# A change to a kernel

A Trainium2 kernel in raw Bass. Each change is traced through the code before it is run; then its result is given, and at the end why.

## The inputs

From the reference program:

~~~python
kernel_name = 'mk_adj_preln_d2_adj_r2_d7995d'
_drawn_inputs = setup_inputs
def setup_inputs(seed: int=0):
    np.random.seed(seed)
    _w = jnp.asarray
    def _rec_inputs():
        import jax
        import jax.numpy as jnp
        _gk = jax.random.key(seed)
        x = -0.0005207 + 1.001 * jax.random.normal(jax.random.fold_in(_gk, 1), (4096, 256), jnp.float32)
        _w = (1.0 + jnp.arange(4096, dtype=jnp.float32)) ** (-0.5)
        _w = _w / _w.mean()
        _pij = jnp.clip(0.00195312 * _w[:, None] * _w[None, :], 0.0, 1.0)
        _a = jax.random.uniform(jax.random.fold_in(_gk, 2), (4096, 4096)) < _pij
        _af = _a.astype(jnp.float32)
        adj = _af
        return (x, adj)
    x, adj = _rec_inputs()
    def _L0_gnn_setup():
        import jax, jax.numpy as jnp
        import numpy as np
        ALPHA = 0.2
        NEG_INF = -1000000000000.0
        key = jax.random.key(seed)
        k1, k2, k3, k4, k5 = jax.random.split(key, 5)
        N, F = (2048, 256)
        inp = jax.random.normal(k1, (N, F), dtype=jnp.float32)
        adj = jax.random.randint(k2, (N, N), 0, 2).astype(jnp.float32)
        W = jax.random.normal(k3, (F, F), dtype=jnp.float32) * (1.414 / np.sqrt(F))
        a = jax.random.normal(k4, (2 * F, 1), dtype=jnp.float32) * 0.05
        wtrans = jax.random.normal(k5, (2 * F, F), dtype=jnp.float32) * (1.414 / np.sqrt(1.5 * F))
        return {'inp': inp, 'adj': adj, 'W': W, 'a': a, 'wtrans': wtrans}
    _L0_gnn_all = _L0_gnn_setup()
    _L0_gnn_in = {k: v for k, v in _L0_gnn_all.items() if k in ('W', 'a', 'wtrans')}
    del _L0_gnn_all
    def _L1_gnn_setup():
        import jax, jax.numpy as jnp
        import numpy as np
        N = 4096
        D = 256
        L = 2
        NEG_SLOPE = 0.01
        def _gat_layer(x, W, adj):
            proj = x @ W
            Wh, Ws = jnp.split(proj, 2, axis=-1)
            scores = Wh @ Ws.T
            a = jax.nn.softmax(scores, axis=-1) * adj
            out = a @ Wh
            out = out + x
            return jax.nn.leaky_relu(out, NEG_SLOPE)
        key = jax.random.key(seed)
        k1, k2, k3 = jax.random.split(key, 3)
        inputs = jax.random.normal(k1, (N, D), dtype=jnp.float32)
        adj = jax.random.randint(k2, (N, N), 0, 2).astype(jnp.float32)
        W_stack = jax.random.normal(k3, (L, D, 2 * D), dtype=jnp.float32) * (1.0 / np.sqrt(D))
        return {'inputs': inputs, 'adj': adj, 'W_stack': W_stack}
    _L1_gnn_all = _L1_gnn_setup()
    _L1_gnn_in = {k: v for k, v in _L1_gnn_all.items() if k in ('W_stack',)}
    del _L1_gnn_all
    return {'x': x, 'adj': adj, 'L0_gnn_W': _L0_gnn_in['W'], 'L0_gnn_a': _L0_gnn_in['a'], 'L0_gnn_wtrans': _L0_gnn_in['wtrans'], 'L1_gnn_W_stack': _L1_gnn_in['W_stack']}
def setup_inputs(seed=0):
    import zlib
    import numpy as np
    out = dict(_drawn_inputs(seed))
    spreads = {}
    factors = {'L1_gnn_W_stack': 4.747}
    for name, (base, spread) in spreads.items():
        noise = np.random.default_rng([zlib.crc32(name.encode()), seed]).standard_normal(out[name].shape)
        drawn = base * np.exp(spread * noise) if base else spread * noise
        out[name] = jnp.asarray(drawn.astype(out[name].dtype))
    for name, factor in factors.items():
        out[name] = (out[name] * factor).astype(out[name].dtype)
    return out
~~~

## The kernel

This version passes the check below. Parts that the changes do not touch are left out, as marked.

~~~python
from contextlib import ExitStack
import concourse.bass as bass
from concourse import mybir
F32 = mybir.dt.float32
F32R = mybir.dt.float32r
ALU = mybir.AluOpType
ACT = mybir.ActivationFunctionType
AX = mybir.AxisListType.X
P = 128
BANK = 512
EPS = 1e-5
SLOPE_0 = 0.2
SLOPE_1 = 0.01
PENALTY = -1e30
LOWEST = -3e38
class Memory:
    def __init__(self, nc, ctx, phase):
        self.nc, self.ctx, self.phase = nc, ctx, phase
    def sbuf(self, name, shape, dtype=F32):
        return self.ctx.enter_context(self.nc.sbuf_tensor(f"{self.phase}_{name}", shape, dtype))
    def psum(self, name, shape):
        return self.ctx.enter_context(self.nc.psum_tensor(f"{self.phase}_{name}", shape, F32))
    def sem(self, name):
        return self.ctx.enter_context(self.nc.semaphore(f"{self.phase}_{name}"))
def wait(eng, sem, count):
    if not isinstance(count, int) or count > 0:
        eng.wait_ge(sem, count)
def in_register(eng, count):
    return count if isinstance(count, int) else eng.to_reg(count)
def pairs_of_tiles(eng, tiles, peel_last, step):
# ... lines 31 to 35 left out
    for t in range(tiles - peel_last, tiles):
        step(t, t % 2, t)
def identity_matrix(pool, ident, zeroed, made):
    pool.memset(ident[:], 0.0).then_inc(zeroed, 1)
    pool.wait_ge(zeroed, 1)
    pool.affine_select(out=ident[:], in_=ident[:], compare_op=ALU.not_equal, fill=1.0, base=0,
                       pattern=[[-1, P]], channel_multiplier=1).then_inc(made, 1)
def three_products(pe, out, lhs, rhs, first, last):
    (lhs_hi, lhs_lo), (rhs_hi, rhs_lo) = lhs, rhs
    pe.matmul(out, lhs_hi, rhs_hi, start=first, stop=False)
    pe.matmul(out, lhs_hi, rhs_lo, start=False, stop=False)
    return pe.matmul(out, lhs_lo, rhs_hi, start=False, stop=last)
class LayerNorm:
    def __init__(self, mem, tiles, width):
# ... lines 50 to 61 left out
        self.normed = mem.sem("normed")
    def statistics(self, dve, row, t):
        dve.bn_stats(self.stats[:, bass.ds(t, 1), :].rearrange("p a s -> p (a s)"), row).then_inc(self.stats_ready, 1)
    def join(self, dve, part, k):
        s, mean, var, diff = self.stats, self.mean[:, part], self.var[:, part], self.diff[:, part]
        dve.wait_ge(self.stats_ready, part.stop)
        dve.tensor_tensor(mean, s[:, part, 1], s[:, part, 4], ALU.add).then_inc(self.join_step, 1)
        dve.tensor_tensor(diff, s[:, part, 1], s[:, part, 4], ALU.subtract).then_inc(self.join_step, 1)
        dve.tensor_tensor(var, s[:, part, 2], s[:, part, 5], ALU.add).then_inc(self.join_step, 1)
        dve.wait_ge(self.join_step, 6 * k + 3)
        dve.tensor_scalar(mean, mean, 0.5, None, ALU.mult).then_inc(self.join_step, 1)
        dve.tensor_tensor(diff, diff, diff, ALU.mult).then_inc(self.join_step, 1)
        dve.tensor_scalar(var, var, 1.0 / self.width, EPS, ALU.mult, ALU.add).then_inc(self.join_step, 1)
        dve.wait_ge(self.join_step, 6 * k + 6)
        dve.scalar_tensor_tensor(out=var, in0=diff, scalar=0.25, in1=var, op0=ALU.mult,
                                 op1=ALU.add).then_inc(self.variance_ready, 1)
    def deviation(self, act, part, k):
        act.wait_ge(self.variance_ready, k + 1)
        act.activation(self.var[:, part], self.var[:, part], ACT.Sqrt).then_inc(self.deviation_ready, 1)
    def affine(self, dve, part, k):
        dve.wait_ge(self.deviation_ready, k + 1)
        dve.reciprocal(self.scale[:, part], self.var[:, part]).then_inc(self.affine_step, 1)
        dve.wait_ge(self.affine_step, 2 * k + 1)
        dve.scalar_tensor_tensor(out=self.shift[:, part], in0=self.mean[:, part], scalar=-1.0,
                                 in1=self.scale[:, part], op0=ALU.mult, op1=ALU.mult).then_inc(self.affine_step, 1)
    def apply(self, act, row, t):
        act.activation(row, row, ACT.Relu, bias=self.shift[:, bass.ds(t, 1)],
                       scale=self.scale[:, bass.ds(t, 1)]).then_inc(self.normed, 1)
def first_block(nc, x, adj, W, a, wtrans, x1_dram, x1_norm):
    N, D = x.shape
    T = N // P
    KT = D // P
    PIECE = 1024
    PIECES = N // PIECE
    GROUPS = N // BANK
    TURNS = BANK // P
    RING = 4
    with ExitStack() as ctx:
        keep = Memory(nc, ctx, "l0")
        h_hi = keep.sbuf("h_hi", [P, T, D], F32R)
        h_lo = keep.sbuf("h_lo", [P, T, D], F32R)
        r_row = keep.sbuf("r_row", [P, N])
        r_row_low = keep.sbuf("r_row_low", [P, N])
        s_high = keep.sbuf("s_high", [P, T])
        ident = keep.sbuf("ident", [P, P])
        wt_hi = keep.sbuf("wt_hi", [P, 2 * KT, D], F32R)
        wt_lo = keep.sbuf("wt_lo", [P, 2 * KT, D], F32R)
        with ExitStack() as inner:
            mem = Memory(nc, inner, "l0a")
            norm = LayerNorm(mem, T, D)
            rows = mem.sbuf("rows", [P, T, D])
            w_in = mem.sbuf("w_in", [P, KT, D])
            w_turned = mem.sbuf("w_turned", [P, KT, D])
            a_in = mem.sbuf("a_in", [P, 2 * KT])
            a_wide = mem.sbuf("a_wide", [P, 2 * KT, P])
            u_row = mem.sbuf("u_row", [P, 2, D])
            ones = mem.sbuf("ones", [P, P])
            wt_in = mem.sbuf("wt_in", [P, 2 * KT, D])
            junk = mem.sbuf("junk", [P, 2, D])
            r_col = mem.sbuf("r_col", [P, T])
            diag = mem.sbuf("diag", [P, 2, TURNS, P])
            turned = mem.psum("turned", [P, KT, D])
            u_psum = mem.psum("u_psum", [P, 2, D])
            r_psum = mem.psum("r_psum", [P, 2, BANK])
            PARTS = 4
            parts = [slice(k * T // PARTS, (k + 1) * T // PARTS) for k in range(PARTS)]
            rows_in = [mem.sem(f"rows_in{k}") for k in range(PARTS)]
            weights_in = mem.sem("weights_in")
            zeroed = mem.sem("zeroed")
            ident_made = mem.sem("ident_made")
            ones_made = mem.sem("ones_made")
            w_turns = mem.sem("w_turns")
            w_copied = mem.sem("w_copied")
            a_spread = mem.sem("a_spread")
            u_ready = mem.sem("u_ready")
            u_copied = mem.sem("u_copied")
            dots_done = mem.sem("dots_done")
            h_hi_made = mem.sem("h_hi_made")
            diag_made = mem.sem("diag_made")
            r_ready = mem.sem("r_ready")
            r_copied = mem.sem("r_copied")
            r_low_copied = mem.sem("r_low_copied")
            wt_hi_made = mem.sem("wt_hi_made")
            with nc.Block() as block:
                @block.sync
                def _(sp):
                    tiled = x.rearrange("(t p) d -> p t d", p=P)
                    for k, part in enumerate(parts):
                        sp.dma_start(rows[:, part, :], tiled[:, part, :]).then_inc(rows_in[k], 16)
                @block.gpsimd
                def _(pool):
                    pool.memset(ones[:], 1.0).then_inc(ones_made, 1)
                    identity_matrix(pool, ident, zeroed, ident_made)
                    pool.wait_ge(weights_in, 48)
                    pool.tensor_copy(wt_hi[:], wt_in[:]).then_inc(wt_hi_made, 1)
                    pool.wait_ge(wt_hi_made, 1)
                    pool.tensor_tensor(wt_lo[:], wt_in[:], wt_hi[:].bitcast(F32), ALU.subtract)
                    for k, part in enumerate(parts):
                        pool.wait_ge(h_hi_made, k + 1)
                        pool.tensor_tensor(h_lo[:, part, :], rows[:, part, :], h_hi[:, part, :].bitcast(F32),
                                           ALU.subtract)
                @block.scalar
                def _(act):
                    act.dma_start(w_in[:], W.rearrange("(k p) n -> p k n", p=P)).then_inc(weights_in, 16)
                    act.dma_start(a_in[:], a.rearrange("(k p) o -> p (k o)", p=P),
                                  allow_slow_non_contiguous=True).then_inc(weights_in, 16)
                    act.dma_start(wt_in[:], wtrans.rearrange("(k p) n -> p k n", p=P)).then_inc(weights_in, 16)
                    def norm_part(k):
                        norm.deviation(act, parts[k], k)
                        act.wait_ge(norm.affine_step, 2 * k + 2)
                        with act.Fori(parts[k].start, parts[k].stop) as t:
                            norm.apply(act, rows[:, bass.ds(t, 1), :].rearrange("p a d -> p (a d)"), t)
                        act.wait_ge(norm.normed, parts[k].stop)
                        act.copy(h_hi[:, parts[k], :], rows[:, parts[k], :]).then_inc(h_hi_made, 1)
                    def diagonals(g):
                        act.wait_ge(dots_done, 2 * TURNS * (g + 1))
                        wait(act, r_ready, g - 1)
                        for k in range(TURNS):
                            act.mul(diag[:, g % 2, k, :], ident[:], r_col[:, g * TURNS + k:g * TURNS + k + 1]
                                    ).then_inc(diag_made, 1)
                    def spread(g):
                        act.wait_ge(r_ready, g + 1)
                        act.copy(r_row[:, g * BANK:(g + 1) * BANK], r_psum[:, g % 2, :]).then_inc(r_copied, 1)
                    act.wait_ge(ident_made, 1)
                    per_part = GROUPS // PARTS
                    for k in range(PARTS + 2):
                        if k < PARTS:
                            norm_part(k)
                        if k >= 2:
                            for g in range((k - 2) * per_part, (k - 1) * per_part):
                                diagonals(g)
                                if g >= 1:
                                    spread(g - 1)
                    spread(GROUPS - 1)
                @block.vector
                def _(dve):
                    dve.wait_ge(weights_in, 48)
                    dve.wait_ge(ones_made, 1)
                    for k in range(2 * KT):
                        dve.tensor_scalar(a_wide[:, k, :], ones[:], a_in[:, k:k + 1],
                                          1.0 - SLOPE_0 if k < KT else 1.0, ALU.mult, ALU.mult
                                          ).then_inc(a_spread, 1)
                    dve.wait_ge(w_turns, 1)
                    dve.tensor_copy(w_turned[:], turned[:]).then_inc(w_copied, 1)
                    def dots(t):
                        row = rows[:, bass.ds(t, 1), :].rearrange("p a d -> p (a d)")
                        dve.wait_ge(norm.normed, t + 1)
                        wait(dve, dots_done, 2 * t)
                        for k, col in ((0, s_high), (1, r_col)):
                            dve.scalar_tensor_tensor(
                                out=junk[:, k, :], in0=row, scalar=1.0, in1=u_row[:, k, :], op0=ALU.mult,
                                op1=ALU.mult, accum_out=col[:, bass.ds(t, 1)]).then_inc(dots_done, 1)
                    def low_row(g):
                        cols = slice(g * BANK, (g + 1) * BANK)
                        dve.wait_ge(r_copied, g + 1)
                        dve.tensor_scalar(r_row_low[:, cols], r_row[:, cols], SLOPE_0, None, ALU.mult)
                    per_part = GROUPS // PARTS
                    for k in range(PARTS + 2):
                        if k < PARTS:
                            dve.wait_ge(rows_in[k], 16)
                            with dve.Fori(parts[k].start, parts[k].stop) as t:
                                norm.statistics(dve, rows[:, bass.ds(t, 1), :].rearrange("p a d -> p (a d)"), t)
                            norm.join(dve, parts[k], k)
                        if 1 <= k <= PARTS:
                            norm.affine(dve, parts[k - 1], k - 1)
                        if k == 1:
                            dve.wait_ge(u_ready, 1)
                            dve.tensor_copy(u_row[:], u_psum[:]).then_inc(u_copied, 1)
                            dve.wait_ge(u_copied, 1)
                        if k >= 2:
                            first = parts[k - 2].start
                            if first == 0:
                                dots(0)
                            with dve.Fori(max(first, 1), parts[k - 2].stop) as t:
                                dots(t)
                    for g in range(GROUPS):
                        low_row(g)
                @block.tensor
                def _(pe):
                    pe.wait_ge(ident_made, 1)
                    pe.wait_ge(weights_in, 48)
                    for k in range(KT):
                        for m in range(KT):
                            last = pe.transpose(turned[:, m, k * P:(k + 1) * P], w_in[:, k, m * P:(m + 1) * P],
                                                ident[:])
                    last.then_inc(w_turns, 1)
                    pe.wait_ge(w_copied, 1)
                    pe.wait_ge(a_spread, 2 * KT)
                    for half in range(2):
                        for k in range(KT):
                            last = pe.matmul(u_psum[:, half, :], a_wide[:, half * KT + k, :], w_turned[:, k, :],
                                             start=(k == 0), stop=(k == KT - 1))
                    last.then_inc(u_ready, 1)
                    for g in range(GROUPS):
                        pe.wait_ge(diag_made, TURNS * (g + 1))
                        wait(pe, r_copied, g - 1)
                        pe.matmul(r_psum[:, g % 2, :], ones[:], diag[:, g % 2, :, :].rearrange("p k n -> p (k n)"),
                                  start=True, stop=True).then_inc(r_ready, 1)
        with ExitStack() as inner:
            mem = Memory(nc, inner, "l0b")
            adj_pieces = mem.sbuf("adj_pieces", [P, PIECES, PIECE])
            score = mem.sbuf("score", [P, PIECE])
            pos = mem.sbuf("pos", [P, N])
            neg = mem.sbuf("neg", [P, 2, N])
# ... lines 266 to 279 left out
            acc = mem.psum("acc", [P, 2, BANK])
            means_psum = mem.psum("means_psum", [P, BANK])
            new_psum = mem.psum("new_psum", [P, BANK])
            adj_in = [mem.sem(f"adj_in{q}") for q in range(PIECES)]
            penalty_ready = mem.sem("penalty_ready")
            score_ready = mem.sem("score_ready")
            pos_masked = mem.sem("pos_masked")
            neg_masked = mem.sem("neg_masked")
# ... lines 288 to 307 left out
            LAG = 3
            G2 = 2 * GROUPS
            with nc.Block() as block:
                @block.sync
                def _(sp):
                    def load(t, q, free):
                        if free is not None:
                            wait(sp, neg_masked, free)
                        sp.dma_start(adj_pieces[:, q, :], adj[bass.ds(t * P, P), q * PIECE:(q + 1) * PIECE]
                                     ).then_inc(adj_in[q], 16)
                    for q in range(PIECES):
                        load(0, q, None)
                    for q in range(PIECES):
                        load(1, q, q + 1)
                    def step(t, u, known):
                        if known is None or known < T - 2:
                            for q in range(PIECES):
                                load(t + 2, q, PIECES * (t + 1) + q + 1)
                        wait(sp, x1_ready, t)
                        sp.dma_start(x_in[:], x[bass.ds(t * P, P), :]).then_inc(x_in_sem, 16)
                        if known != 0:
                            store(t - 1, 1 - u)
                    def store(t, u):
                        sp.dma_start(x1_dram[bass.ds(t * P, P), :], x1[:, u, :]).then_inc(x1_out[u], 16)
                    pairs_of_tiles(sp, T, 2, step)
                    sp.wait_ge(x1_ready, T)
                    store(T - 1, (T - 1) % 2)
                    for u in range(2):
                        sp.wait_ge(x1_out[u], 16 * (T // 2))
                @block.gpsimd
                def _(pool):
                    with pool.Fori(16, 16 * T + 16, 16) as arrived:
                        for q in range(PIECES):
                            pool.wait_ge(adj_in[q], 16)
                            pool.wait_ge(adj_in[q], arrived)
                            pool.tensor_scalar(adj_pieces[:, q, :], adj_pieces[:, q, :], 0.0, PENALTY,
                                               ALU.is_le, ALU.mult).then_inc(penalty_ready, 1)
                @block.scalar
                def _(act):
                    def exponential(t, q, sign, u):
# ... lines 348 to 351 left out
                        act.activation(piece, piece, ACT.Exp, bias=neg_max[:, u, sign:sign + 1],
                                       accum_out=sum_parts[:, u, sign, q:q + 1]).then_inc(done, 1)
                    def split(t, s):
                        n = G2 * t + s
                        act.wait_ge(turns, n + 1)
                        wait(act, products, n - RING + 1)
                        act.copy(turned_hi[:, s % RING, :], turn_psum[:, s % RING, :]).then_inc(hi_ready, 1)
                    def mean_rows(t, sign):
                        act.wait_ge(inverse_ready, t + 1)
                        wait(act, means_turned, t)
                        act.wait_ge(products, G2 * t + GROUPS * (sign + 1))
                        act.mul(means[:, sign, :], acc[:, sign, 0:D], inverse[:, sign:sign + 1]
                                ).then_inc(means_ready, 1)
                    def means_high(t):
                        act.wait_ge(means_turned, t + 1)
                        act.copy(means_hi[:], means_psum[:]).then_inc(means_hi_ready, 1)
                    def exp_low(t):
                        act.wait_ge(new_ready, t + 1)
                        wait(act, elu_ready, t)
                        act.activation(low[:], new_psum[:, 0:D], ACT.Relu, scale=-1.0).then_inc(low_ready, 1)
                        act.wait_ge(low_ready, t + 1)
# ... lines 373 to 398 left out
                def _(dve):
                    def masked(t, k, u, known_prep=None):
                        q, kind = divmod(k, 3)
                        cols = slice(q * PIECE, (q + 1) * PIECE)
                        if kind == 0:
                            if q == 0:
                                wait(dve, neg_max_ready, t)
                            wait(dve, turns, G2 * (t - 1) + 2 * q + 2)
                            dve.wait_ge(penalty_ready, PIECES * t + q + 1)
                            wait(dve, neg_masked, PIECES * t + q)
                            dve.scalar_tensor_tensor(
                                out=score[:], in0=r_row[:, cols], scalar=s_high[:, bass.ds(t, 1)],
                                in1=r_row_low[:, cols], op0=ALU.add, op1=ALU.max).then_inc(score_ready, 1)
                        elif kind == 1:
                            dve.wait_ge(score_ready, 1)
# ... lines 414 to 417 left out
                        else:
                            dve.tensor_tensor_reduce(neg[:, u, cols], adj_pieces[:, q, :], score[:], 1.0, LOWEST,
                                                     ALU.subtract, ALU.max, max_parts[:, 1, q:q + 1]
                                                     ).then_inc(neg_masked, 1)
                    def maxima(t, u):
                        dve.wait_ge(neg_masked, PIECES * (t + 1))
                        dve.tensor_reduce(neg_max[:, u, :], max_parts[:], AX, ALU.max, negate=True
                                          ).then_inc(neg_max_ready, 1)
# ... lines 426 to 431 left out
                    def totals(t, u):
                        dve.wait_ge(pos_exp, PIECES * (t + 1))
                        dve.wait_ge(neg_exp, PIECES * (t + 1))
                        wait(dve, means_ready, 2 * t)
                        for sign in range(2):
                            dve.tensor_reduce(total[:, sign:sign + 1], sum_parts[:, u, sign, :], AX, ALU.add,
# ... lines 438 to 444 left out
                    def finish_elu(t, u):
# ... lines 446 to 448 left out
                        dve.scalar_tensor_tensor(out=x1[:, u, :], in0=new_psum[:, 0:D], scalar=0.0, in1=low[:],
                                                 op0=ALU.max, op1=ALU.add).then_inc(elu_ready, 1)
                        dve.wait_ge(elu_ready, t + 1)
                        dve.wait_ge(x_in_sem, 16 * t + 16)
# ... lines 453 to 477 left out
                def _(pe):
                    def turn(t, s, u):
                        n = G2 * t + s
                        sign, g = divmod(s, GROUPS)
                        rows, done = ((pos, pos_exp), (neg[:, u, :], neg_exp))[sign]
                        pe.wait_ge(done, PIECES * t + g * BANK // PIECE + 1)
                        wait(pe, lo_ready, n - RING + 1)
                        for k in range(TURNS):
                            col = g * BANK + k * P
                            last = pe.transpose(turn_psum[:, s % RING, k * P:(k + 1) * P], rows[:, col:col + P],
                                                ident[:])
                        last.then_inc(turns, 1)
                    def weigh(t, s):
                        n = G2 * t + s
                        sign, g = divmod(s, GROUPS)
                        pe.wait_ge(hi_ready, n + 1)
                        pe.wait_ge(lo_ready, n + 1)
                        if g == 0:
                            wait(pe, means_ready, 2 * (t - 1) + sign + 1)
                        for k in range(TURNS):
                            j = g * TURNS + k
                            cols = slice(k * P, (k + 1) * P)
                            last = three_products(
                                pe, acc[:, sign, 0:D],
                                (turned_hi[:, s % RING, cols], turned_lo[:, s % RING, cols]),
                                (h_hi[:, j, :], h_lo[:, j, :]), j == 0, j == T - 1)
                        last.then_inc(products, 1)
                    def turn_means(t):
                        pe.wait_ge(means_ready, 2 * t + 2)
                        wait(pe, means_lo_ready, t)
                        for k in range(2 * KT):
                            last = pe.transpose(means_psum[:, k * P:(k + 1) * P],
                                                means[:, k // KT, (k % KT) * P:(k % KT + 1) * P], ident[:])
                        last.then_inc(means_turned, 1)
                    def project_means(t):
                        pe.wait_ge(means_lo_ready, t + 1)
                        wait(pe, elu_ready, t)
                        for k in range(2 * KT):
                            cols = slice(k * P, (k + 1) * P)
                            last = three_products(pe, new_psum[:, 0:D], (means_hi[:, cols], means_lo[:, cols]),
                                                  (wt_hi[:, k, :], wt_lo[:, k, :]), k == 0, k == 2 * KT - 1)
                        last.then_inc(new_ready, 1)
                    def step(t, u, known):
                        for s in range(G2):
                            turn(t, s, u)
                            if s >= LAG:
                                weigh(t, s - LAG)
                            elif known != 0:
                                weigh(t - 1, G2 - LAG + s)
                            if known != 0:
                                if s == 5:
                                    turn_means(t - 1)
                                if s == 7:
                                    project_means(t - 1)
                    pairs_of_tiles(pe, T, 2, step)
                    for s in range(G2 - LAG, G2):
                        weigh(T - 1, s)
                    turn_means(T - 1)
                    project_means(T - 1)
def attention_layer(nc, name, v, norm, W, adj, wh_dram, residual, result):
    N, D = v.shape
    T = N // P
    KT = D // P
    PIECE = 1024
    PIECES = N // PIECE
    GROUPS = N // BANK
    TURNS = BANK // P
    RING = 4
    SCORE_BANKS = 4
    TURN_BANKS = 2
    QUADS = T // TURNS
    with ExitStack() as ctx:
        keep = Memory(nc, ctx, name)
        ident = keep.sbuf("ident", [P, P])
# ... lines 552 to 555 left out
        with ExitStack() as inner:
# ... lines 557 to 564 left out
            OUTS = 2 * KT + TURNS * D // BANK
# ... lines 566 to 568 left out
            ident_made = mem.sem("ident_made")
            w_in_sem = mem.sem("w_in_sem")
# ... lines 571 to 606 left out
            def ring(o, u):
                return (OUTS * u + o) % RING
            with nc.Block() as block:
                @block.sync
                def _(sp):
                    sp.dma_start(w_in[:], W.rearrange("(k p) n -> p k n", p=P)).then_inc(w_in_sem, 16)
                    def load(c, u):
                        turned, stored = in_register(sp, c - 1), in_register(sp, 8 * (c - u))
                        wait(sp, v_turned, turned)
                        if norm is not None:
                            wait(sp, v_out[u], stored)
                        sp.dma_start(rows[:, u, :, :], by_tile[:, bass.ds(c * TURNS, TURNS), :]
                                     ).then_inc(rows_in[u], 16)
                        if norm is not None and not (isinstance(c, int) and c == 0):
                            store_rows(c - 1, 1 - u)
                    def store_rows(c, u):
                        sp.wait_ge(norm[1].normed, TURNS * (c + 1))
                        sp.dma_start(v_by_tile[:, bass.ds(c * TURNS, TURNS), :], rows[:, u, :, :]
                                     ).then_inc(v_out[u], 16)
                    def nothing(c, u):
                        pass
                    slots(sp, load, nothing)
                    if norm is not None:
                        store_rows(QUADS - 1, 1)
                        for u in range(2):
                            sp.wait_ge(v_out[u], 8 * QUADS)
                @block.gpsimd
                def _(pool):
                    identity_matrix(pool, ident, zeroed, ident_made)
                    def store_wh(c, u):
                        pool.wait_ge(out_lo_made, OUTS * c + KT)
                        for k in range(TURNS):
                            pool.dma_start(
                                wh_dram[bass.ds((c * TURNS + k) * P, P), :].rearrange("p (h n) -> p h n", n=P),
                                stage[:, u, :, :, k * P:(k + 1) * P].rearrange("p h k n -> p (h k) n")
                            ).then_inc(stage_out[u], 16)
                    def nothing(c, u):
                        pass
                    slots(pool, nothing, store_wh)
                    for u in range(2):
                        pool.wait_ge(stage_out[u], 16 * TURNS * QUADS // 2)
                @block.scalar
                def _(act):
                    if norm is not None:
                        norm[1].deviation(act, slice(0, T), 0)
                        act.wait_ge(norm[1].affine_step, 2)
                    def normalise(c, u):
                        if norm is not None:
                            act.wait_ge(rows_in[u], 8 * (c - u) + 16)
                            for k in range(TURNS):
                                norm[1].apply(act, rows[:, u, k, :], c * TURNS + k)
                    def turned_parts(c, u):
                        if isinstance(c, int) and c == 0:
                            normalise(0, 0)
                        act.wait_ge(v_turned, c + 1)
                        wait(act, out_ready, OUTS * (c - 1))
                        act.copy(vt_hi[:, u, :, :], vt_psum[:, u, :, :]).then_inc(vt_hi_made, 1)
                        if not (isinstance(c, int) and c == QUADS - 1):
                            normalise(c + 1, 1 - u)
                    def high_parts(c, u):
                        for o in range(OUTS):
                            act.wait_ge(out_ready, OUTS * c + o + 1)
                            if o == 0 and (not isinstance(c, int) or c > 1):
                                act.wait_ge(stage_out[u], 8 * TURNS * (c - u))
                            act.copy(split_to(o, c, u, True), out_psum[:, ring(o, u), :]).then_inc(out_hi_made, 1)
                    slots(act, turned_parts, high_parts)
                @block.vector
                def _(dve):
                    if norm is not None:
                        norm[1].join(dve, slice(0, T), 0)
                    dve.wait_ge(w_in_sem, 16)
                    dve.tensor_copy(w_hi[:], w_in[:]).then_inc(w_hi_made, 1)
                    dve.wait_ge(w_hi_made, 1)
                    if norm is not None:
                        norm[1].affine(dve, slice(0, T), 0)
                    dve.tensor_tensor(w_lo[:], w_in[:], w_hi[:].bitcast(F32), ALU.subtract).then_inc(w_lo_made, 1)
                    def turned_parts(c, u):
                        dve.wait_ge(vt_hi_made, c + 1)
                        dve.tensor_tensor(vt_lo[:, u, :, :], vt_psum[:, u, :, :], vt_hi[:, u, :, :].bitcast(F32),
                                          ALU.subtract).then_inc(vt_lo_made, 1)
                    def low_parts(c, u):
                        for o in range(OUTS):
                            dve.wait_ge(out_hi_made, OUTS * c + o + 1)
                            dve.tensor_tensor(split_to(o, c, u, False), out_psum[:, ring(o, u), :],
                                              split_to(o, c, u, True).bitcast(F32), ALU.subtract
                                              ).then_inc(out_lo_made, 1)
                    slots(dve, turned_parts, low_parts)
# ... lines 694 to 731 left out
        with ExitStack() as inner:
# ... lines 733 to 767 left out
            LOADS = 32 if residual is not None else 16
# ... lines 769 to 808 left out
                def _(act):
                    def exponential(t, q, u):
                        if q == 0:
                            act.wait_ge(neg_max_ready, t + 1)
                        piece = rows[:, u, q * PIECE:(q + 1) * PIECE]
                        act.activation(piece, piece, ACT.Exp, bias=neg_max[:, u:u + 1],
                                       accum_out=sum_parts[:, u, q:q + 1]).then_inc(exp_ready, 1)
                    def split(t, g):
                        n = GROUPS * t + g
                        act.wait_ge(turns, n + 1)
                        wait(act, products, n - RING + 1)
                        act.copy(turned_hi[:, g % RING, :], turn_psum[:, g % TURN_BANKS, :]).then_inc(hi_ready, 1)
                    for q in range(PIECES):
                        exponential(0, q, 0)
                    def step(t, u, known):
                        for g in range(GROUPS):
                            split(t, g)
                            if g < PIECES and known != T - 1:
                                exponential(t + 1, g, 1 - u)
                    pairs_of_tiles(act, T, 2, step)
# ... lines 829 to 942 left out
def build(nc, x, adj, W, a, wtrans, w_stack, out):
    N, D = x.shape
    x1 = nc.dram_tensor("x1_rows", (N, D), F32, kind="Internal").ap()
    h2 = nc.dram_tensor("h2_rows", (N, D), F32, kind="Internal").ap()
    v1 = nc.dram_tensor("v1_rows", (N, D), F32, kind="Internal").ap()
    wh = nc.dram_tensor("wh_tiles", (N, 2 * D), F32, kind="Internal").ap()
# ... lines 949 to 953 left out
_INS = ["x", "adj", "L0_gnn_W", "L0_gnn_a", "L0_gnn_wtrans", "L1_gnn_W_stack"]
def kernel(**inputs):
# ... lines 956 to 961 left out
    for name in _INS:
        arr = _np.ascontiguousarray(inputs[name])
        arrays[f"in_{name}_dram"] = arr
        args.append(nc.dram_tensor(f"in_{name}_dram", arr.shape, _mybir.dt.from_np(arr.dtype),
                                   kind="ExternalInput").ap())
    shape = inputs["x"].shape
    args.append(nc.dram_tensor("out_0_dram", shape, _mybir.dt.float32, kind="ExternalOutput").ap())
# ... lines 969 to 972 left out
~~~

## The check

Each version is built for the chip and then run in the instruction-level simulator with its race detector on. The run must end, and the outputs must be finite and agree with the reference within bounds. A version can fail by a data race, a semaphore race, a deadlock, NaN or inf, wrong values, a read of memory that it has not written, or a refusal by the build. The simulator fills memory that was never written with NaN and refuses most reads of bytes that still belong to an earlier tile.

## Change 1, to the kernel above

~~~diff
--- before.py
+++ after.py
@@ -106,27 +106,32 @@
         ident = keep.sbuf("ident", [P, P])
         wt_hi = keep.sbuf("wt_hi", [P, 2 * KT, D], F32R)
         wt_lo = keep.sbuf("wt_lo", [P, 2 * KT, D], F32R)
+        adj_pieces = keep.sbuf("adj_pieces", [P, PIECES, PIECE])
+        adj_in = [keep.sem(f"adj_in{q}") for q in range(PIECES)]
+        penalty_ready = keep.sem("penalty_ready")
         with ExitStack() as inner:
             mem = Memory(nc, inner, "l0a")
             norm = LayerNorm(mem, T, D)
             rows = mem.sbuf("rows", [P, T, D])
             w_in = mem.sbuf("w_in", [P, KT, D])
-            w_turned = mem.sbuf("w_turned", [P, KT, D])
+            w_turned = mem.sbuf("w_turned", [P, KT * D])
             a_in = mem.sbuf("a_in", [P, 2 * KT])
             a_wide = mem.sbuf("a_wide", [P, 2 * KT, P])
-            u_row = mem.sbuf("u_row", [P, 2, D])
+            u_wide = mem.sbuf("u_wide", [P, 2, KT, P])
             ones = mem.sbuf("ones", [P, P])
             wt_in = mem.sbuf("wt_in", [P, 2 * KT, D])
-            junk = mem.sbuf("junk", [P, 2, D])
-            r_col = mem.sbuf("r_col", [P, T])
-            diag = mem.sbuf("diag", [P, 2, TURNS, P])
-            turned = mem.psum("turned", [P, KT, D])
-            u_psum = mem.psum("u_psum", [P, 2, D])
+            h_turned = mem.sbuf("h_turned", [P, 2, KT, BANK])
+            turn_psum = mem.psum("turn_psum", [P, 2, KT, BANK])
+            u_psum = mem.psum("u_psum", [P, 2, KT, P])
             r_psum = mem.psum("r_psum", [P, 2, BANK])
+            s_psum = mem.psum("s_psum", [P, BANK])
             PARTS = 4
             parts = [slice(k * T // PARTS, (k + 1) * T // PARTS) for k in range(PARTS)]
+            per_part = GROUPS // PARTS
             rows_in = [mem.sem(f"rows_in{k}") for k in range(PARTS)]
-            weights_in = mem.sem("weights_in")
+            w_in_sem = mem.sem("w_in_sem")
+            a_in_sem = mem.sem("a_in_sem")
+            wt_in_sem = mem.sem("wt_in_sem")
             zeroed = mem.sem("zeroed")
             ident_made = mem.sem("ident_made")
             ones_made = mem.sem("ones_made")
@@ -135,12 +140,12 @@
             a_spread = mem.sem("a_spread")
             u_ready = mem.sem("u_ready")
             u_copied = mem.sem("u_copied")
-            dots_done = mem.sem("dots_done")
             h_hi_made = mem.sem("h_hi_made")
-            diag_made = mem.sem("diag_made")
+            h_turns = mem.sem("h_turns")
+            h_copied = [mem.sem(f"h_copied{k}") for k in range(KT)]
             r_ready = mem.sem("r_ready")
+            s_ready = mem.sem("s_ready")
             r_copied = mem.sem("r_copied")
-            r_low_copied = mem.sem("r_low_copied")
             wt_hi_made = mem.sem("wt_hi_made")
             with nc.Block() as block:
                 @block.sync
@@ -148,24 +153,30 @@
                     tiled = x.rearrange("(t p) d -> p t d", p=P)
                     for k, part in enumerate(parts):
                         sp.dma_start(rows[:, part, :], tiled[:, part, :]).then_inc(rows_in[k], 16)
+                    for q in range(PIECES):
+                        sp.dma_start(adj_pieces[:, q, :], adj[0:P, q * PIECE:(q + 1) * PIECE]).then_inc(adj_in[q], 16)
                 @block.gpsimd
                 def _(pool):
                     pool.memset(ones[:], 1.0).then_inc(ones_made, 1)
                     identity_matrix(pool, ident, zeroed, ident_made)
-                    pool.wait_ge(weights_in, 48)
+                    pool.wait_ge(wt_in_sem, 16)
                     pool.tensor_copy(wt_hi[:], wt_in[:]).then_inc(wt_hi_made, 1)
                     pool.wait_ge(wt_hi_made, 1)
                     pool.tensor_tensor(wt_lo[:], wt_in[:], wt_hi[:].bitcast(F32), ALU.subtract)
+                    for q in range(PIECES):
+                        pool.wait_ge(adj_in[q], 16)
+                        pool.tensor_scalar(adj_pieces[:, q, :], adj_pieces[:, q, :], 0.0, PENALTY,
+                                           ALU.is_le, ALU.mult).then_inc(penalty_ready, 1)
                     for k, part in enumerate(parts):
                         pool.wait_ge(h_hi_made, k + 1)
                         pool.tensor_tensor(h_lo[:, part, :], rows[:, part, :], h_hi[:, part, :].bitcast(F32),
                                            ALU.subtract)
                 @block.scalar
                 def _(act):
-                    act.dma_start(w_in[:], W.rearrange("(k p) n -> p k n", p=P)).then_inc(weights_in, 16)
+                    act.dma_start(w_in[:], W.rearrange("(k p) n -> p k n", p=P)).then_inc(w_in_sem, 16)
                     act.dma_start(a_in[:], a.rearrange("(k p) o -> p (k o)", p=P),
-                                  allow_slow_non_contiguous=True).then_inc(weights_in, 16)
-                    act.dma_start(wt_in[:], wtrans.rearrange("(k p) n -> p k n", p=P)).then_inc(weights_in, 16)
+                                  allow_slow_non_contiguous=True).then_inc(a_in_sem, 16)
+                    act.dma_start(wt_in[:], wtrans.rearrange("(k p) n -> p k n", p=P)).then_inc(wt_in_sem, 16)
                     def norm_part(k):
                         norm.deviation(act, parts[k], k)
                         act.wait_ge(norm.affine_step, 2 * k + 2)
@@ -173,93 +184,110 @@
                             norm.apply(act, rows[:, bass.ds(t, 1), :].rearrange("p a d -> p (a d)"), t)
                         act.wait_ge(norm.normed, parts[k].stop)
                         act.copy(h_hi[:, parts[k], :], rows[:, parts[k], :]).then_inc(h_hi_made, 1)
-                    def diagonals(g):
-                        act.wait_ge(dots_done, 2 * TURNS * (g + 1))
-                        wait(act, r_ready, g - 1)
-                        for k in range(TURNS):
-                            act.mul(diag[:, g % 2, k, :], ident[:], r_col[:, g * TURNS + k:g * TURNS + k + 1]
-                                    ).then_inc(diag_made, 1)
-                    def spread(g):
+                    def copy_turned(g):
+                        act.wait_ge(h_turns, g + 1)
+                        wait(act, s_ready, g - 1)
+                        act.copy(h_turned[:, g % 2, 0, :], turn_psum[:, g % 2, 0, :]).then_inc(h_copied[0], 1)
+                    def take_r(g):
                         act.wait_ge(r_ready, g + 1)
                         act.copy(r_row[:, g * BANK:(g + 1) * BANK], r_psum[:, g % 2, :]).then_inc(r_copied, 1)
-                    act.wait_ge(ident_made, 1)
-                    per_part = GROUPS // PARTS
-                    for k in range(PARTS + 2):
+                    norm_part(0)
+                    for k in range(1, PARTS + 1):
                         if k < PARTS:
                             norm_part(k)
-                        if k >= 2:
-                            for g in range((k - 2) * per_part, (k - 1) * per_part):
-                                diagonals(g)
-                                if g >= 1:
-                                    spread(g - 1)
-                    spread(GROUPS - 1)
+                        for g in range((k - 1) * per_part, k * per_part):
+                            copy_turned(g)
+                            if g >= 1:
+                                take_r(g - 1)
+                    take_r(GROUPS - 1)
                 @block.vector
                 def _(dve):
-                    dve.wait_ge(weights_in, 48)
+                    def take_statistics(k):
+                        dve.wait_ge(rows_in[k], 16)
+                        with dve.Fori(parts[k].start, parts[k].stop) as t:
+                            norm.statistics(dve, rows[:, bass.ds(t, 1), :].rearrange("p a d -> p (a d)"), t)
+                        norm.join(dve, parts[k], k)
+                    def copy_turned(g):
+                        dve.wait_ge(h_turns, g + 1)
+                        wait(dve, s_ready, g - 1)
+                        dve.tensor_copy(h_turned[:, g % 2, 1, :], turn_psum[:, g % 2, 1, :]
+                                        ).then_inc(h_copied[1], 1)
+                    def take_low_r(g):
+                        cols = slice(g * BANK, (g + 1) * BANK)
+                        dve.wait_ge(r_copied, g + 1)
+                        dve.tensor_scalar(r_row_low[:, cols], r_row[:, cols], SLOPE_0, None, ALU.mult)
+                    take_statistics(0)
+                    dve.wait_ge(a_in_sem, 16)
                     dve.wait_ge(ones_made, 1)
                     for k in range(2 * KT):
                         dve.tensor_scalar(a_wide[:, k, :], ones[:], a_in[:, k:k + 1],
                                           1.0 - SLOPE_0 if k < KT else 1.0, ALU.mult, ALU.mult
                                           ).then_inc(a_spread, 1)
+                    norm.affine(dve, parts[0], 0)
                     dve.wait_ge(w_turns, 1)
-                    dve.tensor_copy(w_turned[:], turned[:]).then_inc(w_copied, 1)
-                    def dots(t):
-                        row = rows[:, bass.ds(t, 1), :].rearrange("p a d -> p (a d)")
-                        dve.wait_ge(norm.normed, t + 1)
-                        wait(dve, dots_done, 2 * t)
-                        for k, col in ((0, s_high), (1, r_col)):
-                            dve.scalar_tensor_tensor(
-                                out=junk[:, k, :], in0=row, scalar=1.0, in1=u_row[:, k, :], op0=ALU.mult,
-                                op1=ALU.mult, accum_out=col[:, bass.ds(t, 1)]).then_inc(dots_done, 1)
-                    def low_row(g):
-                        cols = slice(g * BANK, (g + 1) * BANK)
-                        dve.wait_ge(r_copied, g + 1)
-                        dve.tensor_scalar(r_row_low[:, cols], r_row[:, cols], SLOPE_0, None, ALU.mult)
-                    per_part = GROUPS // PARTS
-                    for k in range(PARTS + 2):
+                    dve.tensor_copy(w_turned[:], turn_psum[:, 0, 0, :]).then_inc(w_copied, 1)
+                    for k in range(1, PARTS + 1):
                         if k < PARTS:
-                            dve.wait_ge(rows_in[k], 16)
-                            with dve.Fori(parts[k].start, parts[k].stop) as t:
-                                norm.statistics(dve, rows[:, bass.ds(t, 1), :].rearrange("p a d -> p (a d)"), t)
-                            norm.join(dve, parts[k], k)
-                        if 1 <= k <= PARTS:
-                            norm.affine(dve, parts[k - 1], k - 1)
+                            take_statistics(k)
+                            norm.affine(dve, parts[k], k)
                         if k == 1:
                             dve.wait_ge(u_ready, 1)
-                            dve.tensor_copy(u_row[:], u_psum[:]).then_inc(u_copied, 1)
-                            dve.wait_ge(u_copied, 1)
-                        if k >= 2:
-                            first = parts[k - 2].start
-                            if first == 0:
-                                dots(0)
-                            with dve.Fori(max(first, 1), parts[k - 2].stop) as t:
-                                dots(t)
-                    for g in range(GROUPS):
-                        low_row(g)
+                            dve.tensor_copy(u_wide[:], u_psum[:]).then_inc(u_copied, 1)
+                        for g in range((k - 1) * per_part, k * per_part):
+                            copy_turned(g)
+                            if g >= 1:
+                                take_low_r(g - 1)
+                    take_low_r(GROUPS - 1)
+                    dve.wait_ge(s_ready, GROUPS)
+                    dve.tensor_copy(s_high[:], s_psum[:, 0:T])
                 @block.tensor
                 def _(pe):
                     pe.wait_ge(ident_made, 1)
-                    pe.wait_ge(weights_in, 48)
+                    pe.wait_ge(w_in_sem, 16)
                     for k in range(KT):
                         for m in range(KT):
-                            last = pe.transpose(turned[:, m, k * P:(k + 1) * P], w_in[:, k, m * P:(m + 1) * P],
-                                                ident[:])
+                            last = pe.transpose(turn_psum[:, 0, 0, m * D + k * P:m * D + (k + 1) * P],
+                                                w_in[:, k, m * P:(m + 1) * P], ident[:])
                     last.then_inc(w_turns, 1)
                     pe.wait_ge(w_copied, 1)
                     pe.wait_ge(a_spread, 2 * KT)
                     for half in range(2):
+                        for m in range(KT):
+                            for k in range(KT):
+                                last = pe.matmul(u_psum[:, half, m, :], w_turned[:, k * D + m * P:k * D + (m + 1) * P],
+                                                 a_wide[:, half * KT + k, :], start=(k == 0), stop=(k == KT - 1))
+                    last.then_inc(u_ready, 1)
+                    def turn_group(g):
+                        pe.wait_ge(norm.normed, TURNS * (g + 1))
                         for k in range(KT):
-                            last = pe.matmul(u_psum[:, half, :], a_wide[:, half * KT + k, :], w_turned[:, k, :],
+                            wait(pe, h_copied[k], g - 1)
+                        for i in range(TURNS):
+                            for k in range(KT):
+                                last = pe.transpose(turn_psum[:, g % 2, k, i * P:(i + 1) * P],
+                                                    rows[:, g * TURNS + i, k * P:(k + 1) * P], ident[:])
+                        last.then_inc(h_turns, 1)
+                    def scores_of_group(g):
+                        for k in range(KT):
+                            pe.wait_ge(h_copied[k], g + 1)
+                        wait(pe, r_copied, g - 1)
+                        for k in range(KT):
+                            last = pe.matmul(r_psum[:, g % 2, :], u_wide[:, 1, k, :], h_turned[:, g % 2, k, :],
                                              start=(k == 0), stop=(k == KT - 1))
-                    last.then_inc(u_ready, 1)
-                    for g in range(GROUPS):
-                        pe.wait_ge(diag_made, TURNS * (g + 1))
-                        wait(pe, r_copied, g - 1)
-                        pe.matmul(r_psum[:, g % 2, :], ones[:], diag[:, g % 2, :, :].rearrange("p k n -> p (k n)"),
-                                  start=True, stop=True).then_inc(r_ready, 1)
+                        last.then_inc(r_ready, 1)
+                        for i in range(TURNS):
+                            t = g * TURNS + i
+                            for k in range(KT):
+                                last = pe.matmul(s_psum[:, t:t + 1], h_turned[:, g % 2, k, i * P:(i + 1) * P],
+                                                 u_wide[:, 0, k, 0:1], start=(k == 0), stop=(k == KT - 1))
+                        last.then_inc(s_ready, 1)
+                    turn_group(0)
+                    pe.wait_ge(u_copied, 1)
+                    for g in range(1, GROUPS):
+                        turn_group(g)
+                        scores_of_group(g - 1)
+                    scores_of_group(GROUPS - 1)
         with ExitStack() as inner:
             mem = Memory(nc, inner, "l0b")
-            adj_pieces = mem.sbuf("adj_pieces", [P, PIECES, PIECE])
             score = mem.sbuf("score", [P, PIECE])
             pos = mem.sbuf("pos", [P, N])
             neg = mem.sbuf("neg", [P, 2, N])
@@ -280,8 +308,6 @@
             acc = mem.psum("acc", [P, 2, BANK])
             means_psum = mem.psum("means_psum", [P, BANK])
             new_psum = mem.psum("new_psum", [P, BANK])
-            adj_in = [mem.sem(f"adj_in{q}") for q in range(PIECES)]
-            penalty_ready = mem.sem("penalty_ready")
             score_ready = mem.sem("score_ready")
             pos_masked = mem.sem("pos_masked")
             neg_masked = mem.sem("neg_masked")
@@ -311,12 +337,9 @@
                 @block.sync
                 def _(sp):
                     def load(t, q, free):
-                        if free is not None:
-                            wait(sp, neg_masked, free)
+                        wait(sp, neg_masked, free)
                         sp.dma_start(adj_pieces[:, q, :], adj[bass.ds(t * P, P), q * PIECE:(q + 1) * PIECE]
                                      ).then_inc(adj_in[q], 16)
-                    for q in range(PIECES):
-                        load(0, q, None)
                     for q in range(PIECES):
                         load(1, q, q + 1)
                     def step(t, u, known):
@@ -336,7 +359,7 @@
                         sp.wait_ge(x1_out[u], 16 * (T // 2))
                 @block.gpsimd
                 def _(pool):
-                    with pool.Fori(16, 16 * T + 16, 16) as arrived:
+                    with pool.Fori(32, 16 * T + 16, 16) as arrived:
                         for q in range(PIECES):
                             pool.wait_ge(adj_in[q], 16)
                             pool.wait_ge(adj_in[q], arrived)
~~~

### Trace

1. The hunks in order, with N=4096, D=256, T=32, KT=2, PIECES=4, GROUPS=8, TURNS=4.
 - `adj_pieces`, `adj_in`, `penalty_ready` move from the l0b scope to `keep`.
 - l0a loses `u_row`, `junk`, `r_col`, `diag`, `turned`. It gains `u_wide`, `h_turned`, `turn_psum` (2x2 banks) and `s_psum`, and `w_turned` is flattened.
 - `weights_in` splits into `w_in_sem`, `a_in_sem`, `wt_in_sem`; `h_turns`, `h_copied[0..1]`, `s_ready` are new.
 - SP loads adjacency tile 0 in the first block and Pool makes its penalties there.
 - ACT: `diagonals`/`spread` become `copy_turned`/`take_r`.
 - DVE: `dots` goes; `copy_turned`, `take_low_r` and a final copy to `s_high` come.
 - PE: `u` in column form, `turn_group`, `scores_of_group`.
 - l0b: `load(0, ...)` is removed and Pool's loop starts at 32.

2. Space. Kept SBUF per partition: 65536 (h) + 32768 (r rows) + 128 + 512 + 8192 (wt) + 16384 (adj) = 123520. l0a without the norm: rows 32768, w_in 2048, w_turned 2048, a_in 16, a_wide 2048, u_wide 2048, ones 512, wt_in 4096, h_turned 8192 = 53776. The norm's arrays are small (`__init__` is left out). About 179 KB is far below 208 KiB. In l0b the same `adj_pieces` bytes only change scope.

3. PSUM: `turn_psum` is 2*2*512*4 = 8192 B, 4 banks; `u_psum` 2*2*128*4 = 2048 B, 1; `r_psum` 2; `s_psum` 1. That is 8 banks exactly, each tensor a whole number of banks. It fits.

4. Does each consumer still wait for its own weight? PE waits `w_in_sem` 16 and `ident_made`. DVE waits `a_in_sem` 16 and `ones_made` before `a_wide`. Pool waits `wt_in_sem` 16. ACT no longer reads `ident`, so its dropped wait protects nothing. One DMA per semaphore, so 16 is the full increment.

5. The u values. Transposes put W[k*P+p, m*P+n'] at `turn_psum[n',0,0,m*D+k*P+p]`; the highest column is 511, within one bank. `w_turned[:, k*D+m*P...]` is therefore [n', d'] of W[m*P+d', k*P+n']. Times `a_wide[half*KT+k]` over k this gives u[m*P+d'] in all 128 columns. The four groups share a bank but run one after another; as the Trainium skill's PSUM page states, `start` clears bits, not data, so finished groups stand. Layout and flags hold.

6. The scores. `r_psum[j,node]` = sum over k of u_wide[d',1,k,j]*h_turned[d',k,node]: r for each node, on every partition, as `r_row` needs. `s_psum[node,t]` uses the turned tile as stationary and `u_wide[:,0,k,0:1]`, width 1: s with the factor 0.8 from `a_wide`. Group pairs for t close before t+1 starts, so no partial sum loses its bit. All 32 columns are written (t = 4g+i) and only `0:T` is read. Both operands are plain F32 in SBUF, output F32. Precision: the old u already went through fp32 PE products, and the old r was spread by one; r and s now take them in place of DVE dots, over 256 terms. No narrowing appears.

7. Is `turn_psum` slot 0 overwritten while DVE reads it for `w_turned`? PE passes `pe.wait_ge(w_copied, 1)` before `turn_group(0)`. For group 2, `wait(pe, h_copied[k], 1)` for both k means ACT and DVE have emptied slot 0. Group 7 waits for 6, and group 5 (same slot) is the sixth copy. ACT reads bank (slot,0), DVE reads bank (slot,1), PE writes the other slot, so no bank is in use by two engines at once.

8. `h_turned` reuse: copying group g waits `s_ready` g-1, i.e. scores of group g-2 done. At g=2 this is 1; at g=7 it is 6. `s_ready` sits on the last matmul, after the r matmuls; the PE page says matmuls complete in program order, so reads for r are over too. PE reads `h_turned` after `h_copied[k]` >= g+1. `r_psum`: group 2 waits `r_copied` 1, group 7 waits 6, correct for two slots.

9. Raw rows: `turn_group(g)` waits `normed` 4(g+1), and only ACT's in-order `apply` increments it. `h_hi` and `h_lo` only read rows later, so no write follows the transposes. The DVE reads by statistics precede `apply` through join, deviation and affine.

10. Could the engines lock up? DVE: statistics 0, a_wide, `affine(0)` needing ACT's deviation 0 (available after join 0), then `w_turns` from PE, which needs only loads and ident. k=1: statistics 1, `affine(1)` needs deviation 1; ACT reaches it after `norm_part(0)`. DVE then takes `u_ready`, giving `u_copied` before `copy_turned(0)`. PE has issued `turn_group(0)` (normed 4) before waiting for `u_copied`. Then `turn_group(1)` needs normed 8, all of part 0, and scores 0 release `take_r(0)` and `take_low_r(0)`.

11. Middle trip, k=2: ACT's `norm_part(2)` needs DVE's join 2, which comes after `take_low_r(0)`, itself needing ACT's earlier `take_r(0)`. Groups 2 and 3 need normed 12 and 16 from part 1. `take_r(2)` needs scores 2, after `turn_group(3)`; group 4 is not needed yet. PE waits at `scores_of_group(2)` for `h_copied[0]` 3, from ACT's `copy_turned(2)` after `norm_part(2)`, so normed 20 is already met at `turn_group(4)`. Last, k=4: groups 6 and 7 need 28 and 32, from part 3 at k=3; `take_r(7)`, `take_low_r(7)` and `s_ready` 8 follow scores 7. No cycle.

12. DVE reads after writes: `u_wide` is read by PE behind `u_copied`; `r_row` by DVE behind `r_copied`; `affine` waits on its own step. `s_high` is written last without an increment and read in the next block. What orders it? The block's end, which also carries `r_row_low` and `wt_lo`; no in-block reader exists.

13. Adjacency. First block: SP brings `adj_in[q]` to 16, Pool waits 16 and raises `penalty_ready` to 4. Do values survive into the next block? `x1_norm` is handed into `first_block` while `norm[1].join` runs in another block, so semaphores cross blocks by design, and no clear is printed. Second block: DVE at t=0 waits q+1, met by 4. `load(1,q)` waits `neg_masked` q+1, so the DMA follows the reader. Pool's loop runs 32..512, 31 trips for tiles 1..31; DVE at t=1 needs 4+q+1, given by trip one. `load(2,q)` needs `neg_masked` 4+q+1, after Pool's trip one, so only one load per semaphore is outstanding. The last is 16*32 = 512, matching the loop's last value.

14. Pool in the first block waits for adjacency before `h_lo`; SP issues those DMAs without waits, so it only delays. The middle of `masked` and hidden parts of l0b are left out and the diff does not alter them.

15. Weighing: no suspicion leads to a failure. The riskiest new access is PE overwriting a `turn_psum` slot emptied by two engines; `wait(pe, h_copied[k], g - 1)` for each k closes it. The unforced residue is the exact PSUM fit and `s_high` through the block end. The forecast is that the version passes.

Verdict before the run: it passes the check (chance of passing: 88 in 100).

### Result

The version passed the check.

## Why change 1 passed

A near version failed with a data race:

~~~text
PsumBankConflict: PSUM bank conflict (core 0): Activation READ(l0a_r_psum) and the earlier DVE READ(l0a_r_psum) both use PSUM bank 5, partitions 0-31, and nothing orders them: the earlier instruction is DVE instruction #43 and engine Activation is only synchronized with DVE instructions through #41.
[cut]
~~~

From that version to this one:

~~~diff
--- before.py
+++ after.py
@@ -147,5 +147,4 @@
             s_ready = mem.sem("s_ready")
             r_copied = mem.sem("r_copied")
-            r_low_copied = mem.sem("r_low_copied")
             wt_hi_made = mem.sem("wt_hi_made")
             with nc.Block() as block:
@@ -215,7 +214,7 @@
                                         ).then_inc(h_copied[1], 1)
                     def take_low_r(g):
-                        dve.wait_ge(r_ready, g + 1)
-                        dve.tensor_scalar(r_row_low[:, g * BANK:(g + 1) * BANK], r_psum[:, g % 2, :], SLOPE_0, None,
-                                          ALU.mult).then_inc(r_low_copied, 1)
+                        cols = slice(g * BANK, (g + 1) * BANK)
+                        dve.wait_ge(r_copied, g + 1)
+                        dve.tensor_scalar(r_row_low[:, cols], r_row[:, cols], SLOPE_0, None, ALU.mult)
                     take_statistics(0)
                     dve.wait_ge(a_in_sem, 16)
@@ -272,5 +271,4 @@
                             pe.wait_ge(h_copied[k], g + 1)
                         wait(pe, r_copied, g - 1)
-                        wait(pe, r_low_copied, g - 1)
                         for k in range(KT):
                             last = pe.matmul(r_psum[:, g % 2, :], u_wide[:, 1, k, :], h_turned[:, g % 2, k, :],
~~~

The two score copies are the easiest place to break. After `r_ready`, ACT's `take_r(g)` reads `r_psum[:, g % 2, :]`. In this version DVE's `take_low_r(g)` waits `dve.wait_ge(r_copied, g + 1)` and reads `r_row[:, cols]` in SBUF, so DVE never touches an `r_psum` bank.

The near version waited only for `r_ready` and read `r_psum[:, g % 2, :]` itself. Both engines were then released by the same PE increment, with nothing between them. The message names exactly that pair, an Activation read and an earlier DVE read of `l0a_r_psum` in bank 5. With `turn_psum` in banks 0 to 3 and `u_psum` in bank 4, bank 5 is the slot of even groups. `r_low_copied` held back only PE's reuse of the slot; it did not order the two readers.

The rule comes from the message and agrees with the Trainium skill's PSUM page: two engines on one bank and quadrant collide, reads against reads included. By that page the near version could also do harm on a chip, whenever the two reads overlap in time (not run).

In the group copies ACT and DVE read different banks, `turn_psum[:, g % 2, 0, :]` and `turn_psum[:, g % 2, 1, :]`, and `h_copied[k]` holds PE off both. DVE's earlier read of `turn_psum[:, 0, 0, :]` for `w_turned` is ordered before ACT's first read of that bank through `w_copied` and `h_turns`. The only reader of `r_psum` is ACT, so `wait(pe, r_copied, g - 1)` alone protects the slot.

The trace in hindsight. The forecast was right. Steps 7, 8 and 12 decided it: separate `turn_psum` banks, `r_psum` reuse behind `r_copied`, and "`r_row` by DVE behind `r_copied`". The trace never said that this last line also keeps DVE out of the bank that ACT reads, which is the risk the near run exposed. Recounting gives 123520 and 53776 bytes, 8 PSUM banks and 31 Pool trips, as written. Step 13's claim that semaphores cross blocks "by design" leaned on lines of `build` that are left out, and step 2 took the norm's arrays as small from a left-out `__init__`. The pass settles for the simulator that `adj_in` and `penalty_ready` keep their values and that the block end orders `s_high`; the exact PSUM fit is accepted too.

To carry over. When a change lets ACT and DVE both consume a matmul result, list every engine that reads each PSUM bank and find a wait between each pair, two readers included. A shared wait on the producer does not order them.
